# A change to a kernel

A Trainium2 kernel in raw Bass. Each change is traced through the code before it is run; then its result is given, and at the end why.

## The inputs

From the reference program:

~~~python
kernel_name = 'mk_adj_seq_d1_adj_128_027991'
_drawn_inputs = setup_inputs
def setup_inputs(seed: int = 0):
    np.random.seed(seed)
    _w = jnp.asarray
    def _rec_inputs():
        import jax
        import jax.numpy as jnp
        _gk = jax.random.key(seed)
        x = -0.003407 + 1.001 * jax.random.normal(jax.random.fold_in(_gk, 1), (3327, 128), jnp.float32)
        _a = jax.random.bernoulli(jax.random.fold_in(_gk, 2), 0.00120228, (3327, 3327))
        adj = _a.astype(jnp.int32)
        return x, adj
    x, adj = _rec_inputs()
    def _L0_gnn_setup():
        import jax, jax.numpy as jnp
        import numpy as np
        LAYER_IDX = 2
        T = 5
        K = 2
        EXP_DILATION = False
        QUANTILES = (0.25, 0.5, 0.75)
        SELF_RATIO = 0.5
        USE_SELF = True
        RESIDUAL = True
        key = jax.random.key(seed)
        kx, ka, kw = jax.random.split(key, 3)
        N, D = (1024, 128)
        x = jax.random.normal(kx, (N, D), dtype=jnp.float32)
        A = (jax.random.uniform(ka, (N, N)) < 0.05).astype(jnp.int32)
        W = jax.random.normal(kw, (D, D), dtype=jnp.float32) / np.sqrt(D).astype(np.float32)
        b = jnp.zeros((D,), dtype=jnp.float32)
        return {'x': x, 'A': A, 'W': W, 'b': b}
    _L0_gnn_all = _L0_gnn_setup()
    _L0_gnn_in = {k: v for k, v in _L0_gnn_all.items() if k in ('W', 'b', )}
    del _L0_gnn_all
    return {
        "x": x,
        "adj": adj,
        "L0_gnn_W": _L0_gnn_in["W"],
        "L0_gnn_b": _L0_gnn_in["b"],
    }
def setup_inputs(seed=0):
    import zlib
    import numpy as np
    out = dict(_drawn_inputs(seed))
    spreads = {'L0_gnn_b': (0.0, 0.1)}
    factors = {}
    for name, (base, spread) in spreads.items():
        noise = np.random.default_rng([zlib.crc32(name.encode()), seed]).standard_normal(out[name].shape)
        drawn = base * np.exp(spread * noise) if base else spread * noise
        out[name] = jnp.asarray(drawn.astype(out[name].dtype))
    for name, factor in factors.items():
        out[name] = (out[name] * factor).astype(out[name].dtype)
    return out
~~~

## The kernel

This version passes the check below. Parts that the changes do not touch are left out, as marked.

~~~python
from contextlib import ExitStack
import concourse.bass as bass
import numpy as np
from concourse import mybir
F32 = mybir.dt.float32
BF16 = mybir.dt.bfloat16
I32 = mybir.dt.int32
U32 = mybir.dt.uint32
ALU = mybir.AluOpType
ACT = mybir.ActivationFunctionType
AX = mybir.AxisListType
P = 128
D = 128
NT = 26
NP = NT * P
BLOCKS = ((0, 3), (3, 6), (6, 9), (9, 12), (12, 15), (15, 18), (18, 22), (22, 26))
COUNT_FIRST = (7, 12, 14, 18, 19)
NB = len(BLOCKS)
PAIRS = 3
ALONE = 2 * PAIRS
LAST = NB - 1
# ... lines 22 to 27 left out
SW = NP // STRIPS
HW = SW // 2
QW = SW // 4
QSTEP = 256
ID_BITS = 10
KEYS = 8
MID = 16
# ... lines 35 to 37 left out
NDUMMY = NB * P + MID
ROWS = DUMMY + NDUMMY
# ... lines 40 to 46 stand in the diff
def block_of(t):
    return next(b for b, (first, end) in enumerate(BLOCKS) if first <= t < end)
# ... lines 49 to 52 left out
def build(nc, N, x_table, xT_in, adj, wT_in, b, flag_rows, out):
    with ExitStack() as ctx:
        def sb(name, shape, dt):
            return ctx.enter_context(nc.sbuf_tensor(name, shape, dt))
        def psum(name, shape, dt=F32):
            return ctx.enter_context(nc.psum_tensor(name, shape, dt))
        def sem(name):
            return ctx.enter_context(nc.semaphore(name))
# ... lines 61 to 64 left out
        w_pool = sb("w_pool", [P, D], F32)
# ... lines 66 to 70 left out
        ident = sb("ident", [P, P], F32)
        ones_bf = sb("ones_bf", [P, P], BF16)
        ones_f = sb("ones_f", [P, P], F32)
        before, whole = [sb("before", [P, P], BF16)[:]], [sb("whole", [P, P], BF16)[:]]
# ... lines 75 to 83 left out
        dummy_row = sb("dummy_row", [P, NB + 1], F32)
# ... lines 85 to 115 left out
        bound_s = [sb(f"bound_s{i}", [P, 2], F32) for i in range(2)]
# ... lines 117 to 125 left out
        gath_s = [sb(f"gath_s{i}", [P, KEYS, D], F32) for i in range(2)]
# ... lines 127 to 130 left out
        pick = sb("pick", [P, 3, D], F32)
        a_low, a_sum = order[:, 0:4, :], pick[:, 0:2, :]
        agg = sb("agg", [P, NB, D], F32)
        spots = [sb(f"spots{i}", [P, 3 * P], F32) for i in range(2)]
        comb = [sb(f"comb{i}", [P, WIDE * P], F32) for i in range(2)]
        y_sb = sb("y_sb", [P, D], F32)
        res = [sb(f"res{i}", [P, WIDE, D], F32) for i in range(2)]
        mrec = sb("mrec", [MID, 35], F32)
        mwords = sb("mwords", [MID, 32], I32)
# ... lines 140 to 144 left out
        mtop = sb("mtop", [MID, MID], F32)
        mgone = sb("mgone", [MID, 3], F32)
# ... lines 147 to 165 stand in the diff
        bad = sb("bad", [P, NB + 2 * NT], F32)
        bad_t = sb("bad_t", [P, 2, NB], F32)
        places = sb("places", [P, NT, 2], F32)
        negative = sb("negative", [P, 2 * NT], F32)
        slow_sum = sb("slow_sum", [P, 1], F32)
        slow_n = sb("slow_n", [P, 1], I32)
# ... lines 172 to 184 left out
        late_spots = free[:, 0:4 * WIDE * P].rearrange("p (b r) -> p b r", b=4)
        mval = free[:, 4 * WIDE * P:5 * WIDE * P].rearrange("p (g m s) -> p g m s", g=2, m=MID)
# ... lines 187 to 189 left out
        msort = quads_a[:, 0, 0:2, :].rearrange("p g (m s) -> p g m s", s=8)
# ... lines 191 to 198 left out
        def late_at(b):
            return late_pairs[:, b - 2, :] if b < 4 else late_spots[:, b - 4, 0:rows_of(b)]
        ps_w = [[psum(f"ps_w{i}{h}", [P, 512]) for h in range(2)] for i in range(2)]
        ps_place = psum("ps_place", [P, 512])
        ps_out = [psum(f"ps_out{i}", [P, 512]) for i in range(2)]
        ps_comb = psum("ps_comb", [P, 512])
        ps_class = [bank[:, 0:NT].rearrange("p (t c) -> p t c", c=2) for bank in (ps_place, ps_out[1])]
        ps_mid = ps_w[0][0][:, 0:NB]
        ps_mT = ps_w[0][0][:, 256:512]
# ... lines 208 to 216 stand in the diff
        s_step = sem("vector_step")
        s_bzero = sem("bias_rows_cleared")
# ... lines 219 to 224 left out
        s_kept = sem("places_kept")
        s_class = sem("rows_classed")
        s_place = sem("places_counted")
        s_hot = sem("hot_ready")
        s_w = sem("words_filled")
        s_wread = sem("words_read")
        s_ismid = sem("mid_flags_ready")
        s_midsum = sem("mid_flags_summed")
# ... lines 233 to 238 stand in the diff
        s_rows = sem("rows_of_slots_ready")
        s_spots = sem("spots_ready")
        s_near = sem("distances_ready")
        s_spots_late = sem("late_spots_ready")
        s_pads = sem("pads_written")
        s_gath_a = sem("rows_a_gathered")
        s_gath_b = [sem(f"rows_b_gathered{i}") for i in range(2)]
        s_gath_s = [sem(f"rows_alone_gathered{i}") for i in range(2)]
# ... lines 247 to 259 stand in the diff
        s_scat = sem("mid_rows_added")
        s_mkeys = sem("mid_keys_ready")
        s_mspread = sem("mid_keys_spread")
        s_mdiag = sem("mid_weights_ready")
        s_mwide = sem("mid_weights_spread")
# ... lines 265 to 268 left out
        s_slps = sem("slow_count_in_psum")
# ... lines 270 to 273 left out
        s_mval = sem("mid_values_ready")
        s_magg = sem("mid_agg_ready")
        s_myps = sem("mid_y_in_psum")
        s_my = sem("mid_y_ready")
        s_slsum = sem("slow_summed")
        s_sln = sem("slow_count_ready")
# ... lines 280 to 290 left out
        def _(sp):
            def load(t):
                if t >= RING:
                    sp.wait_ge(s_sq, t - RING + 1)
                if t >= IN_FLIGHT:
                    u = t - IN_FLIGHT
                    sp.wait_ge(s_adj[u % RING], 16 * (u // RING + 1))
                sp.dma_start(adj_ring[t % RING][:], adj[t * P:(t + 1) * P, :]).then_inc(s_adj[t % RING], 16)
            def write_out(u):
                first, end = BLOCKS[u]
                sp.wait_ge(s_res, u + 1)
                sp.dma_start(out[first * P:end * P, :].rearrange("(t p) d -> p t d", p=P),
                             res[u % 2][:, 0:end - first, :]).then_inc(s_out[u], 16)
            for t in range(NT):
                load(t)
            sp.dma_start(xT[:, 0:EARLY * P], xT_in[:, 0:EARLY * P]).then_inc(s_xT, 16)
            sp.dma_start(xT[:, EARLY * P:NP], xT_in[:, EARLY * P:NP]).then_inc(s_xT_late, 16)
# ... lines 308 to 315 stand in the diff
                    sp.wait_ge(s_res, LAST + 1)
                else:
# ... lines 318 to 323 stand in the diff
                sp.wait_ge(s_out[LAST], 32)
                sp.wait_ge(s_scat, 16)
                sp.dma_start(flag_rows[0:NP].rearrange("(t p) -> p t", p=P), over_i[:],
                             allow_slow_non_contiguous=True).then_inc(s_slsc, 16)
                sp.wait_ge(s_slbad, 16 * (NB + 1))
                sp.dma_start(slow_row, flag_rows[0:N].rearrange("(a n) -> a n", a=1)).then_inc(s_slin, 16)
                sp.wait_ge(s_slin, 16)
                with sp.Fori(0, N) as r:
                    is_slow = sp.value_load(slow_row[0:1, bass.ds(r, 1)], min_val=0, max_val=1)
                    with sp.If(is_slow > 0):
                        sp.dma_start(a_row[:, 0:N], adj[bass.ds(r, 1), 0:N].broadcast_to([P, N])).then_inc(s_ra, 16)
                        sp.wait_ge(s_ro, 1)
                        sp.sem_clear(s_ro)
                        sp.dma_start(out[bass.ds(r, 1), :].rearrange("a d -> d a"), out_col[:],
                                     allow_slow_non_contiguous=True).then_inc(s_rw, 16)
                        sp.wait_ge(s_rw, 16)
                        sp.sem_clear(s_rw)
            for u in range(LAST):
                sp.wait_ge(s_out[u], 16)
            sp.wait_ge(s_out[LAST], 32)
            sp.wait_ge(s_scat, 16)
        @block.gpsimd
        def _(pool):
            steps = [0]
            def step(ins):
                steps[0] += 1
                ins.then_inc(s_pool_step, 1)
                pool.wait_ge(s_pool_step, steps[0])
# ... lines 352 to 380 left out
            numbers(meta[:, :, 1], [[P, NT]], 0, 0)
            step(numbers(meta[:, :, 2], [[0, NT]], 0, 1))
            nc.gpsimd.sem_inc(s_const, 1)
            step(nc.gpsimd.memset(ident[:], 0.0))
# ... lines 385 to 390 stand in the diff
            numbers(row_nos[:], [[1, WIDE * P]], 1, 0)
            numbers(row_base[:, 0:ALONE + 1], [[3 * P, ALONE + 1]], -1, 0)
            nc.gpsimd.memset(row_base[:, LAST:NB], float(BLOCKS[LAST][0] * P - 1))
            numbers(dummy_row[:], [[P, NB + 1]], DUMMY, 1)
# ... lines 395 to 404 left out
            nc.gpsimd.sem_inc(s_const, 1)
# ... lines 406 to 425 left out
            gather_alone(1)
            pool.wait_ge(s_midx, 1)
# ... lines 428 to 435 stand in the diff
            pool.wait_ge(s_my, 1)
# ... lines 437 to 442 stand in the diff
                flags = flag_rows.rearrange("(r a) -> r a", a=1)
                for c in range(NB + 1):
# ... lines 445 to 450 left out
        def _(act):
# ... lines 452 to 466 left out
            def write_pads(j):
                act.wait_ge(s_first, j - 1)
                nc.scalar.activation(gath_b[j % 2][:, KEYS - 2:KEYS, :], pads[:], ACT.Copy).then_inc(s_pads, 1)
            def comb_copy(b):
                n = rows_of(b)
                act.wait_ge(s_combps, b + 1)
                if b >= 2:
                    act.wait_ge(s_outps, b - 1)
                nc.scalar.activation(comb[b % 2][:, 0:n], ps_comb[:, 0:n], ACT.Copy).then_inc(s_comb, 1)
            def out_copy(b):
# ... lines 477 to 480 left out
                nc.scalar.activation(res[b % 2][:, 0:n, :], ps_out[b % 2][:, 0:n * D].rearrange("p (t d) -> p t d", d=D),
                                     ACT.Copy).then_inc(s_res, 1)
            def find_spots(b):
                at = late_at(b)
                act.wait_ge(s_rows, b // 2 + 1 if b < ALONE else b - PAIRS + 1)
                nc.scalar.activation(at, row_nos[:, 0:rows_of(b)], ACT.Square, bias=row_use[:, b:b + 1],
                                     scale=-1.0).then_inc(s_near, 1)
                act.wait_ge(s_near, b - 1)
                nc.scalar.activation(at, at, ACT.Relu, bias=ones_f[:, 0:1], scale=-1.0).then_inc(s_spots_late, 1)
# ... lines 490 to 494 left out
            for t in range(NT):
# ... lines 496 to 499 left out
                if t == 8:
                    act.wait_ge(s_vconst, 1)
                    for u in range(2):
                        last = nc.scalar.activation(mgath[:, u, :], mid_pads[:], ACT.Copy)
                    last.then_inc(s_mpads, 1)
# ... lines 505 to 509 left out
            find_spots(2)
            find_spots(3)
# ... lines 512 to 520 stand in the diff
            find_spots(7)
            out_copy(3)
# ... lines 523 to 527 left out
            nc.scalar.activation(mspots[:], row_nos[0:MID, :], ACT.Square, bias=mlast[:, 2:3],
                                 scale=-1.0).then_inc(s_mnear, 1)
            act.wait_ge(s_mnear, 1)
            nc.scalar.activation(mspots[:], mspots[:], ACT.Relu, bias=ones_f[0:MID, 0:1],
                                 scale=-1.0).then_inc(s_mspots, 1)
# ... lines 533 to 535 left out
            for sign in range(2):
                for u in range(2):
                    last = nc.scalar.activation(
                        mval[:, sign, :, u * 8:u * 8 + 8],
                        ps_mT[:, u * P:(u + 1) * P].rearrange("p (m s) -> p m s", s=8), ACT.Copy,
                        scale=-1.0 if sign else 1.0)
            last.then_inc(s_mval, 1)
# ... lines 543 to 551 stand in the diff
                                 ACT.Copy).then_inc(s_res, 1)
        @block.tensor
        def _(pe):
            def count_places(t):
                pe.wait_ge(s_class, t + 1)
                b = block_of(t)
                first = BLOCKS[b][0]
                at = place_of(t)
                nc.tensor.matmul(at, level_row, level[:, t, :], start=True, stop=False, skip_group_check=True)
                for u in range(first, t + 1):
                    up = before if u == t else whole
                    if b < ALONE:
                        six = b % 2
                        nc.tensor.matmul(at, up[0], classes[:, u, :], start=False, stop=False, skip_group_check=True)
                        last = nc.tensor.matmul(at[:, six:six + 1], up[1], classes[:, u, 1 - six:2 - six],
                                                start=False, stop=(u == t), skip_group_check=True)
                    else:
                        last = nc.tensor.matmul(at[:, 0:1], up[0], classes[:, u, 0:1], start=False, stop=(u == t),
                                                skip_group_check=True)
                last.then_inc(s_place, 1)
            def number_words(b):
                if b >= 2:
                    pe.wait_ge(s_wread, b - 1)
                for h in range(2):
                    part = slice(h * HW, (h + 1) * HW)
                    nc.tensor.matmul(ps_w[b % 2][h][:, 0:HW], unit_rows[:], word_no[:, part],
                                     start=True, stop=False, skip_group_check=True)
            def fill_words(t):
                b = block_of(t)
                end = t == last_tile(b)
                pe.wait_ge(s_hot, t + 1)
                for s in range(STRIPS):
                    for h in range(2):
                        first = s * SW + h * HW
                        last = nc.tensor.matmul(ps_w[b % 2][h][:, 0:HW], hot[t % 3][:, s, :],
# ... lines 587 to 591 left out
                last.then_inc(s_w, 1)
            def count_mid():
                pe.wait_ge(s_midsum, 1)
                nc.tensor.matmul(ps_mid, before[0], is_mid[:], start=True, stop=False, skip_group_check=True)
                nc.tensor.matmul(ps_mid[:, 1:NB], whole[0], mid_sum[:, 0:NB - 1], start=False, stop=True,
                                 skip_group_check=True).then_inc(s_mplace, 1)
            def collect_mid():
                pe.wait_ge(s_mhot, 1)
                for b in range(NB):
# ... lines 601 to 611 stand in the diff
                else:
                    pe.wait_ge(s_spots_late, b - 1)
                    at = late_at(b)
                if b >= 1:
                    pe.wait_ge(s_comb, b)
                nc.tensor.matmul(ps_comb[:, 0:rows_of(b)], agg[:, b, :], at, start=True, stop=True).then_inc(s_combps, 1)
            def own_part(b):
                first, end = BLOCKS[b]
# ... lines 620 to 626 left out
                if b == 1:
                    pe.wait_ge(s_kept, 1)
                if b >= 2:
                    pe.wait_ge(s_res, b - 1)
                bank = ps_out[b % 2]
# ... lines 632 to 637 left out
            def listed_part(b):
                first, end = BLOCKS[b]
                pe.wait_ge(s_comb, b + 1)
                for t in range(end - first):
                    last = nc.tensor.matmul(ps_out[b % 2][:, t * D:(t + 1) * D], comb[b % 2][:, t * P:(t + 1) * P],
                                            w_pool[:], start=False, stop=True, skip_group_check=True)
                last.then_inc(s_outps, 1)
            last_first, last_end = BLOCKS[LAST]
            def last_bank(t):
                return ps_out[1 - t // 2][:, t % 2 * D:t % 2 * D + D]
            def own_part_last():
                pe.wait_ge(s_res, LAST)
                for h in range(2):
                    nc.tensor.matmul(ps_out[1 - h][:, 0:2 * D], ones_bf[0:3 * SPACE, :],
                                     b_parts[:, 0:2, :].rearrange("p t d -> p (t d)"), start=True, stop=False,
                                     skip_group_check=True)
                for t in range(WIDE):
                    nc.tensor.matmul(last_bank(t), xT[:, (last_first + t) * P:(last_first + t + 1) * P], w_dense[:],
                                     start=False, stop=False, skip_group_check=True)
# ... lines 657 to 671 stand in the diff
                    pe.wait_ge(s_my, 1)
                for t in range(2 * h, 2 * h + 2):
# ... lines 674 to 683 stand in the diff
            pe.wait_ge(s_const, 1)
            count_places(0)
            for t in range(NT):
                if t + 1 < NT and t in COUNT_FIRST:
# ... lines 688 to 712 left out
            turn(5)
            pe.wait_ge(s_mkeys, 1)
# ... lines 715 to 742 stand in the diff
                pe.wait_ge(s_slin, 16)
                with pe.Fori(0, N) as r:
                    is_slow = pe.value_load(slow_row[0:1, bass.ds(r, 1)], min_val=0, max_val=1)
                    with pe.If(is_slow > 0):
                        pe.wait_ge(s_rc, 1)
                        pe.sem_clear(s_rc)
                        nc.tensor.matmul(ps_comb[:, 0:1], wT[:], comb_col[:], start=True, stop=True).then_inc(s_rp, 1)
        @block.vector
        def _(dve):
            v = nc.vector
            steps = [0]
            def did(ins):
                steps[0] += 1
                ins.then_inc(s_step, 1)
                return steps[0]
            def need(n):
                dve.wait_ge(s_step, n)
            def step(ins):
                need(did(ins))
# ... lines 762 to 770 left out
            def prepare():
# ... lines 772 to 791 left out
                dve.sem_inc(s_vconst, 1)
            def place_rows(t):
                dve.wait_ge(s_place, t + 1)
# ... lines 795 to 805 left out
                last.then_inc(s_hot, 1)
            def list_words(b):
# ... lines 808 to 813 left out
                dve.sem_inc(s_wread, 1)
            def find_keys(blocks):
# ... lines 816 to 820 left out
                v.tensor_scalar(is_mid[:, first:end], n, 11.0, 2.0, ALU.is_ge, ALU.mult).then_inc(s_ismid, 1)
# ... lines 822 to 862 left out
            def list_pair(j):
# ... lines 864 to 869 left out
                dve.sem_inc(s_idx_a, 1)
# ... lines 871 to 874 left out
                dve.sem_inc(s_idx_b, 1)
# ... lines 876 to 881 left out
                dve.sem_inc(s_rows, 1)
            def list_alone(i):
# ... lines 884 to 895 left out
                dve.sem_inc(s_rows, 1)
# ... lines 897 to 899 left out
            def place_mid():
                dve.wait_ge(s_mplace, 1)
                v.tensor_tensor(hot_mid[:], slot_code[:, 0:MID].unsqueeze(1).broadcast_to([P, NB, MID]),
                                ps_mid.unsqueeze(2).broadcast_to([P, NB, MID]), ALU.is_equal).then_inc(s_mhot, 1)
                did(v.tensor_scalar(bad_t[:, 1, :], ps_mid, float(MID - OUT_OF_CLASS), None, ALU.is_lt))
            def low_high(dst_lo, dst_hi, a, c):
                if dst_lo is not None:
                    last = v.tensor_tensor(dst_lo, a, c, ALU.min)
                if dst_hi is not None:
                    last = v.tensor_tensor(dst_hi, a, c, ALU.max)
                did(last)
            def layer_done():
                need(steps[0])
            def pool_a(j):
# ... lines 914 to 921 left out
                dve.sem_inc(s_agg_a, 1)
# ... lines 923 to 931 left out
            def merge_quads():
                A, B, S = quads_a, quads_b, merged
# ... lines 934 to 940 left out
            def merge_middle():
                S = merged
                low_high(S[:, 4:6, :], S[:, 6:8, :], S[:, 10:12, :], S[:, 0:2, :])
                layer_done()
            def pool_b_ends():
                S, T = merged, order
                v.tensor_tensor(T[:, 3, :], S[:, 3, :], S[:, 4, :], ALU.max)
                step(v.tensor_tensor(T[:, 0:3, :], S[:, 3:8:2, :], S[:, 4:9:2, :], ALU.min))
            def pool_b_picks(j):
                T = order
# ... lines 951 to 953 left out
                v.tensor_tensor(agg[hi, 2 * j, :], pick[hi, 0, :], pick[hi, 1, :], ALU.add)
                step(v.tensor_tensor(agg[lo, 2 * j + 1, :], pick[lo, 0, :], pick[lo, 1, :], ALU.add))
                dve.sem_inc(s_agg_b, 1)
            def gathered_b(j):
# ... lines 958 to 970 stand in the diff
                v.tensor_copy(res[LAST % 2][:, 2:4, :],
                              ps_out[0][:, 0:2 * D].rearrange("p (t d) -> p t d", d=D)).then_inc(s_res_late, 1)
            for t in range(NT):
# ... lines 974 to 995 left out
                if t == 12:
                    gathered_b(0)
                    sort_pairs(gath_b[0])
                    dve.sem_inc(s_first, 1)
# ... lines 1000 to 1008 left out
                if t == 19:
                    gathered_b(1)
                    sort_pairs(gath_b[1])
                    dve.sem_inc(s_first, 1)
# ... lines 1013 to 1022 left out
                if t == 23:
                    pool_a(2)
                    gathered_b(2)
                    sort_pairs(gath_b[0])
                    dve.sem_inc(s_first, 1)
# ... lines 1028 to 1036 stand in the diff
            list_alone(1)
            place_mid()
            pool_b_picks(2)
            S, T = merged, order
            gath = gath_s[0]
            pg = gath[:].rearrange("p (a c) d -> p a c d", c=2)
            pb = quads_b[:].rearrange("p q (h c) d -> p (q h) c d", c=2)
            qa = quads_a[:].rearrange("p q (h c) d -> p q h (c d)", h=2)
            qb = quads_b[:].rearrange("p q (h c) d -> p q h (c d)", h=2)
            n = mrec[:, 0:1]
# ... lines 1047 to 1059 stand in the diff
            need(g1)
            g2 = did(v.scalar_tensor_tensor(out=mgone[:, 1:2], in0=n, scalar=14.0, in1=mgone[:, 0:1], op0=ALU.is_ge,
                                            op1=ALU.add))
# ... lines 1063 to 1073 left out
            A, B = quads_a, quads_b
# ... lines 1075 to 1102 left out
            dve.sem_inc(s_mkeys, 1)
            counted = did(v.tensor_reduce(mcount[:], mfound[:], AX.X, ALU.add))
            need(both)
            did(v.tensor_tensor(T[:, 3:5, :], S[:, 3:6:2, :], S[:, 4:7:2, :], ALU.max))
# ... lines 1107 to 1150 stand in the diff
            bad_rows = bad[:, NB:].rearrange("p (t c) -> p t c", c=2)
            signs = negative[:].rearrange("p (t c) -> p t c", c=2)
            did(v.tensor_scalar(negative[:], places[:].rearrange("p t c -> p (t c)"), 0.0, None, ALU.is_lt))
            did(v.scalar_tensor_tensor(out=bad_t[:, 0, :], in0=counts, scalar=6.0, in1=valid[:], op0=ALU.is_ge,
# ... lines 1155 to 1159 left out
            v.scalar_tensor_tensor(out=bad_rows[:, first_alone:NT, :], in0=alone_rows,
                                   scalar=float(P - OUT_OF_CLASS), in1=signs[:, first_alone:NT, :],
                                   op0=ALU.is_ge, op1=ALU.mult)
            did(v.tensor_tensor(bad[:, 0:NB], bad_t[:, 0, :], bad_t[:, 1, :], ALU.subtract))
# ... lines 1164 to 1209 stand in the diff
                restart()
                step(v.tensor_copy(flag_t[:], dummy_row[:]))
                step(v.tensor_tensor(flag_t[:, 0:NB], rec[:, :, 1], rec[:, :, 2], ALU.add))
                step(v.tensor_tensor(flag_t[:, 0:NB], flag_t[:, 0:NB], dummy_row[:, 0:NB], ALU.subtract))
# ... lines 1214 to 1280 left out
    N = x.shape[0]
# ... lines 1282 to 1299 left out
    N = x.shape[0]
# ... lines 1301 to 1310 left out
~~~

## The check

Each version is built for the chip and then run in the instruction-level simulator with its race detector on. The run must end, and the outputs must be finite and agree with the reference within bounds. A version can fail by a data race, a semaphore race, a deadlock, NaN or inf, wrong values, a read of memory that it has not written, or a refusal by the build. The simulator fills memory that was never written with NaN and refuses most reads of bytes that still belong to an earlier tile.

## Change 1, to the kernel above

~~~diff
--- before.py
+++ after.py
@@ -40,7 +40,7 @@
 BIG = float(np.finfo(np.float32).max)
 THIRD_HALF = float(np.float32(0.5) * np.float32(1.0 / 3.0))
 UNIT = float(1 << ID_BITS)
-WARM = 24
+WARM = 12
 WARM_LATE = 3
 WIDE = 4
 EARLY = BLOCKS[3][1]
@@ -147,19 +147,20 @@
         mfound = sb("mfound", [MID, MID], F32)
         mcount = sb("mcount", [MID, 1], F32)
         mless2 = sb("mless2", [MID, 1], F32)
-        mvalid = sb("mvalid", [MID, 2], F32)
+        mvalid = sb("mvalid", [MID, 1], F32)
+        medge = sb("medge", [MID, 2], F32)
+        msign = sb("msign", [MID, 3], F32)
         mbad = sb("mbad", [MID, 1], F32)
         moff = sb("moff", [MID, 1], F32)
         mrow = sb("mrow", [MID, 1], U32)
         mlast = sb("mlast", [MID, 4], F32)
         mkeys = sb("mkeys", [MID, MID], F32)
-        mdiag = sb("mdiag", [MID, 2, MID], F32)
+        mweigh = sb("mweigh", [MID, 7], F32)
+        mdiag = sb("mdiag", [MID, 5, MID], F32)
         msel = sb("msel", [P, 2, 8], F32)
         midx_f = sb("midx_f", [P, 2], F32)
         midx = sb("midx", [P, 2], U32)
         mgath = sb("mgath", [P, 2, D], F32)
-        mwt = sb("mwt", [P, 4, MID], F32)
-        mscale = sb("mscale", [P, MID], F32)
         mpart = sb("mpart", [P, MID, 5], F32)
         maggT = sb("maggT", [P, MID], F32)
         my = sb("my", [MID, D], F32)
@@ -208,9 +209,8 @@
         ps_mrec = ps_w[0][1][0:MID, 0:35]
         ps_my = ps_w[0][1][0:MID, 128:128 + D]
         ps_slow = ps_place[:, 96:97]
-        ps_y = ps_w[1][0][:, 0:D]
         ps_mkeys = ps_place[:, 64:64 + MID]
-        ps_mn = ps_w[0][1][:, 256:256 + 2 * MID]
+        ps_mn = ps_w[0][1][:, 256:256 + 5 * MID].rearrange("p (q m) -> p q m", m=MID)
         s_const = sem("pool_constants_ready")
         s_vconst = sem("vector_constants_ready")
         s_pool_step = sem("pool_step")
@@ -233,6 +233,7 @@
         s_mplace = sem("mid_places_counted")
         s_mhot = sem("mid_hot_ready")
         s_mrec = sem("mid_rows_collected")
+        s_mcopy = sem("mid_rows_copied")
         s_idx_a = sem("indices_a_ready")
         s_idx_b = sem("indices_b_ready")
         s_idx_s = sem("indices_alone_ready")
@@ -247,13 +248,12 @@
         s_first = sem("slots_b_read")
         s_agg_a = sem("agg_a_ready")
         s_agg_b = sem("agg_b_ready")
-        s_agg_s = sem("agg_alone_ready")
-        s_picks = sem("last_values_picked")
+        s_agg_s = sem("agg_last_ready")
+        s_picks = sem("values_alone_picked")
         s_res_late = sem("last_half_of_out_ready")
         s_combps = sem("comb_in_psum")
         s_comb = sem("comb_ready")
-        s_yps = sem("last_sums_in_psum")
-        s_y = sem("last_sums_ready")
+        s_comb_late = sem("last_half_of_comb_ready")
         s_outps = sem("out_in_psum")
         s_res = sem("out_ready")
         s_out = [sem(f"out_written{b}") for b in range(NB)]
@@ -308,8 +308,6 @@
             sp.dma_start(b_col[:], b.rearrange("(d a) -> d a", a=1)).then_inc(s_b_in, 16)
             for u in range(LAST):
                 write_out(u)
-            sp.wait_ge(s_sln, 1)
-            n_slow = sp.value_load(slow_n[0:1, 0:1], min_val=0, max_val=N)
             for h in range(2):
                 at = (BLOCKS[LAST][0] + 2 * h) * P
                 if h == 0:
@@ -318,6 +316,8 @@
                     sp.wait_ge(s_res_late, 1)
                 sp.dma_start(out[at:at + 2 * P, :].rearrange("(t p) d -> p t d", p=P),
                              res[LAST % 2][:, 2 * h:2 * h + 2, :]).then_inc(s_out[LAST], 16)
+            sp.wait_ge(s_sln, 1)
+            n_slow = sp.value_load(slow_n[0:1, 0:1], min_val=0, max_val=N)
             with sp.If(n_slow > 0):
                 for u in range(LAST):
                     sp.wait_ge(s_out[u], 16)
@@ -385,6 +385,10 @@
             nc.gpsimd.affine_select(out=ident[:], in_=ident[:], compare_op=ALU.not_equal, fill=1.0, base=0,
                                     pattern=[[-1, P]], channel_multiplier=1)
             nc.gpsimd.memset(ones_f[:], 1.0)
+            for k in range(2):
+                nc.gpsimd.memset(medge[:, k:k + 1], 15.0 - 2 * k)
+            for k in range(3):
+                nc.gpsimd.memset(msign[:, k:k + 1], 1.0 if k == 1 else -1.0)
             numbers(slot_no[:], [[1, MID]], 0, 0)
             for s in range(STRIPS):
                 nc.gpsimd.memset(bit_mask[:, s:s + 1], (1 << (ID_BITS + s)) + (1 << ID_BITS) - 1)
@@ -428,8 +432,6 @@
             pool.wait_ge(s_mpads, 1)
             for u in range(2):
                 gather(mgath, midx, u, s_mgath)
-            pool.wait_ge(s_sln, 1)
-            n_slow = pool.value_load(slow_n[0:1, 0:1], min_val=0, max_val=N)
             for b in range(LAST):
                 pool.wait_ge(s_out[b], 16)
             pool.wait_ge(s_mrow, 1)
@@ -437,6 +439,8 @@
             nc.gpsimd.indirect_dma_start(
                 out, bass.IndirectOffsetOnAxis(ap=mrow[:], axis=0), my[:], None,
                 bounds_check=ROWS - 1, oob_is_err=True, compute_op=ALU.add).then_inc(s_scat, 16)
+            pool.wait_ge(s_sln, 1)
+            n_slow = pool.value_load(slow_n[0:1, 0:1], min_val=0, max_val=N)
             with pool.If(n_slow > 0):
                 pool.wait_ge(s_slsc, 16)
                 pool.wait_ge(s_slidx, 1)
@@ -512,9 +516,16 @@
             find_spots(4)
             find_spots(5)
             find_spots(6)
+            act.wait_ge(s_hot, NT)
+            for k in range(2):
+                last = nc.scalar.activation(places[:, k:NT:2, :], ps_class[k], ACT.Copy)
+            last.then_inc(s_kept, 1)
             comb_copy(1)
             out_copy(0)
             out_copy(1)
+            act.wait_ge(s_mrec, 1)
+            nc.scalar.activation(mrec[:], ps_mrec, ACT.Copy)
+            nc.scalar.activation(mwords[:], ps_mrec[:, 3:35], ACT.Copy, scale=UNIT).then_inc(s_mcopy, 1)
             comb_copy(2)
             out_copy(2)
             comb_copy(3)
@@ -543,9 +554,7 @@
             act.wait_ge(s_myps, 1)
             nc.scalar.activation(my[:], ps_my, ACT.Copy).then_inc(s_my, 1)
             act.wait_ge(s_combps, NB)
-            nc.scalar.activation(comb[LAST % 2][:, 0:P], ps_comb[:, 0:P], ACT.Copy).then_inc(s_comb, 1)
-            act.wait_ge(s_yps, 1)
-            nc.scalar.activation(y_sb[:], ps_y, ACT.Copy).then_inc(s_y, 1)
+            nc.scalar.activation(comb[LAST % 2][:, 0:2 * P], ps_comb[:, 0:2 * P], ACT.Copy).then_inc(s_comb, 1)
             act.wait_ge(s_outps, LAST + 1)
             act.wait_ge(s_out[LAST - 2], 16)
             nc.scalar.activation(res[LAST % 2][:, 0:2, :], ps_out[1][:, 0:2 * D].rearrange("p (t d) -> p t d", d=D),
@@ -601,11 +610,8 @@
                     last = nc.tensor.matmul(ps_mrec, hot_mid[:, b, :], rec[:, b, :], start=(b == 0), stop=(b == NB - 1))
                 last.then_inc(s_mrec, 1)
             def turn(b):
-                if b < ALONE:
-                    pe.wait_ge(s_agg_a, b // 2 + 1)
-                    pe.wait_ge(s_agg_b, b // 2 + 1)
-                else:
-                    pe.wait_ge(s_agg_s, b - ALONE + 1)
+                pe.wait_ge(s_agg_a, b // 2 + 1)
+                pe.wait_ge(s_agg_b, b // 2 + 1)
                 if b < 2:
                     pe.wait_ge(s_spots, b + 1)
                     at = spots[b][:]
@@ -657,15 +663,20 @@
             def keep_busy(n):
                 for _ in range(n):
                     nc.tensor.matmul(ps_w[1][1][:, 0:HW], ones_bf[:], sq_ring[0][:, 0:HW], start=True, stop=True)
-            def turn_last():
-                pe.wait_ge(s_comb, LAST)
+            def turn_alone():
+                pe.wait_ge(s_spots_late, ALONE - 1)
+                pe.wait_ge(s_comb, ALONE)
                 for k, part in enumerate((order[:, 1, :], pick[:, 0, :], pick[:, 1, :])):
                     pe.wait_ge(s_picks, k + 1)
-                    last = nc.tensor.matmul(ps_comb[:, 0:P], part, ident[:], start=(k == 0), stop=(k == 2))
+                    last = nc.tensor.matmul(ps_comb[:], part, late_at(ALONE), start=(k == 0), stop=(k == 2))
                 last.then_inc(s_combps, 1)
-            def weigh_last():
-                pe.wait_ge(s_comb, NB)
-                nc.tensor.matmul(ps_y, comb[LAST % 2][:, 0:P], w_pool[:], start=True, stop=True).then_inc(s_yps, 1)
+            def turn_last():
+                pe.wait_ge(s_spots_late, LAST - 1)
+                pe.wait_ge(s_comb, LAST)
+                pe.wait_ge(s_agg_s, 1)
+                for h, bank in enumerate((ps_comb, ps_w[1][0])):
+                    nc.tensor.matmul(bank[:, 0:2 * P], agg[:, LAST, :], late_spots[:, 3, 2 * h * P:(2 * h + 2) * P],
+                                     start=True, stop=True).then_inc(s_combps, 1)
             def long_part(h):
                 if h == 0:
                     pe.wait_ge(s_mspots, 1)
@@ -674,10 +685,12 @@
                     nc.tensor.matmul(last_bank(t), mspots[:, t * P:(t + 1) * P], my[:], start=False, stop=False,
                                      skip_group_check=True)
             def listed_part_last():
-                pe.wait_ge(s_spots_late, LAST - 1)
-                pe.wait_ge(s_y, 1)
                 for t in range(WIDE):
-                    last = nc.tensor.matmul(last_bank(t), late_spots[:, 3, t * P:(t + 1) * P], y_sb[:], start=False,
+                    if t == 0:
+                        pe.wait_ge(s_comb, NB)
+                    if t == 2:
+                        pe.wait_ge(s_comb_late, 1)
+                    last = nc.tensor.matmul(last_bank(t), comb[LAST % 2][:, t * P:(t + 1) * P], w_pool[:], start=False,
                                             stop=True, skip_group_check=True)
                     if t % 2:
                         last.then_inc(s_outps, 1)
@@ -715,28 +728,27 @@
             nc.tensor.matmul(ps_mkeys, spread[:], mkeys[:], start=True, stop=True).then_inc(s_mspread, 1)
             listed_part(5)
             own_part(6)
+            turn_alone()
             pe.wait_ge(s_mdiag, 1)
-            nc.tensor.matmul(ps_mn, ones_f[0:MID, :], mdiag[:].rearrange("p a m -> p (a m)"), start=True,
-                             stop=True).then_inc(s_mwide, 1)
-            turn(6)
+            nc.tensor.matmul(ps_w[0][1][:, 256:256 + 5 * MID], ones_f[0:MID, :],
+                             mdiag[:].rearrange("p q m -> p (q m)"), start=True, stop=True).then_inc(s_mwide, 1)
             listed_part(6)
-            pe.wait_ge(s_slsum, 1)
-            nc.tensor.matmul(ps_slow, ones_f[:], slow_sum[:], start=True, stop=False)
-            nc.tensor.matmul(ps_slow, ones_f[0:MID, :], mbad[:], start=False, stop=True).then_inc(s_slps, 1)
-            own_part_last()
             pe.wait_ge(s_mgath, 32)
             for u in range(2):
                 last = nc.tensor.transpose(ps_mT[:, u * P:(u + 1) * P], mgath[:, u, :], ident[:])
             last.then_inc(s_mT, 1)
+            own_part_last()
             keep_busy(WARM)
             pe.wait_ge(s_magg, 1)
             nc.tensor.matmul(ps_my, maggT[:], wT[:], start=True, stop=True).then_inc(s_myps, 1)
             keep_busy(WARM_LATE)
+            for h in range(2):
+                long_part(h)
             turn_last()
-            long_part(0)
-            weigh_last()
-            long_part(1)
             listed_part_last()
+            pe.wait_ge(s_slsum, 1)
+            nc.tensor.matmul(ps_slow, ones_f[:], slow_sum[:], start=True, stop=False)
+            nc.tensor.matmul(ps_slow, ones_f[0:MID, :], mbad[:], start=False, stop=True).then_inc(s_slps, 1)
             pe.wait_ge(s_sln, 1)
             n_slow = pe.value_load(slow_n[0:1, 0:1], min_val=0, max_val=N)
             with pe.If(n_slow > 0):
@@ -958,13 +970,19 @@
                 dve.wait_ge(s_gath_b[j % 2], KEYS * 16 * (j // 2 + 1))
             def pick_last():
                 S, T = merged, order
+                dve.wait_ge(s_combps, ALONE + 1)
                 v.tensor_tensor(T[:, 3:5, :], S[:, 3:6:2, :], S[:, 4:7:2, :], ALU.max)
-                v.tensor_tensor(T[:, 0:3, :], S[:, 3:8:2, :], S[:, 4:9:2, :], ALU.min).then_inc(s_picks, 1)
-                dve.wait_ge(s_picks, 1)
-                v.scalar_tensor_tensor(out=pick[:, 0, :], in0=T[:, 0, :], scalar=bound_s[1][:, 0:1],
-                                       in1=T[:, 3, :], op0=ALU.max, op1=ALU.min).then_inc(s_picks, 1)
+                step(v.tensor_tensor(T[:, 0:3, :], S[:, 3:8:2, :], S[:, 4:9:2, :], ALU.min))
+                first = did(v.scalar_tensor_tensor(out=pick[:, 0, :], in0=T[:, 0, :], scalar=bound_s[1][:, 0:1],
+                                                   in1=T[:, 3, :], op0=ALU.max, op1=ALU.min))
                 v.scalar_tensor_tensor(out=pick[:, 1, :], in0=T[:, 4, :], scalar=bound_s[1][:, 1:2],
-                                       in1=T[:, 2, :], op0=ALU.max, op1=ALU.min).then_inc(s_picks, 1)
+                                       in1=T[:, 2, :], op0=ALU.max, op1=ALU.min)
+                need(first)
+                step(v.tensor_tensor(pick[:, 2, :], pick[:, 0, :], T[:, 1, :], ALU.add))
+                v.tensor_tensor(agg[:, LAST, :], pick[:, 2, :], pick[:, 1, :], ALU.add).then_inc(s_agg_s, 1)
+            def copy_comb_half():
+                dve.wait_ge(s_combps, NB + 1)
+                v.tensor_copy(comb[LAST % 2][:, 2 * P:4 * P], ps_w[1][0][:, 0:2 * P]).then_inc(s_comb_late, 1)
             def copy_last_half():
                 dve.wait_ge(s_outps, LAST + 2)
                 dve.wait_ge(s_out[LAST - 2], 16)
@@ -1028,9 +1046,6 @@
                 if t == 24:
                     sort_quads()
                     merge_quads()
-            for k in range(2):
-                last = v.tensor_copy(places[:, k:NT:2, :], ps_class[k])
-            last.then_inc(s_kept, 1)
             merge_middle()
             pool_b_ends()
             list_words(7)
@@ -1047,13 +1062,10 @@
             flat = mcodes[:].rearrange("p w s -> p (w s)")
             dve.wait_ge(s_gath_s[0], KEYS * 16)
             did(v.tensor_tensor(pb[:, :, 0, :], pg[:, :, 0, :], pg[:, :, 1, :], ALU.min))
-            dve.wait_ge(s_mrec, 1)
-            step(v.tensor_copy(mrec[:], ps_mrec))
-            whole = did(v.tensor_scalar(mwords[:], mrec[:, 3:35], UNIT, None, ALU.mult))
+            dve.wait_ge(s_mcopy, 1)
             g1 = did(v.tensor_scalar(mgone[:, 0:1], n, 12.0, 5.0, ALU.is_ge, ALU.add))
             v.tensor_scalar(mless2[:], n, -2.0, None, ALU.add)
             pairs = did(v.tensor_tensor(pb[:, :, 1, :], pg[:, :, 0, :], pg[:, :, 1, :], ALU.max))
-            need(whole)
             coded = did(v.tensor_tensor(mcodes[:], mwords[:].unsqueeze(2).broadcast_to([MID, 32, STRIPS]),
                                         bit_mask[0:MID, :].unsqueeze(1).broadcast_to([MID, 32, STRIPS]),
                                         ALU.bitwise_and))
@@ -1107,44 +1119,72 @@
             need(counted)
             checked = did(v.scalar_tensor_tensor(out=mvalid[:, 0:1], in0=mcount[:], scalar=mgone[:, 2:3],
                                                  in1=mless2[:], op0=ALU.subtract, op1=ALU.is_equal))
-            v.tensor_scalar(mdiag[:, 0, :], ident[0:MID, 0:MID], n, None, ALU.mult)
             row = did(v.tensor_tensor(mlast[:, 0:1], mrec[:, 1:2], mrec[:, 2:3], ALU.add))
-            ends = did(v.tensor_tensor(T[:, 0:3, :], S[:, 3:8:2, :], S[:, 4:9:2, :], ALU.min))
+            v.tensor_tensor(T[:, 0:3, :], S[:, 3:8:2, :], S[:, 4:9:2, :], ALU.min).then_inc(s_picks, 1)
             need(checked)
-            scaled = did(v.tensor_scalar(mvalid[:, 1:2], mvalid[:, 0:1], THIRD_HALF, None, ALU.mult))
+            scaled = did(v.tensor_scalar(mweigh[:, 4:7], msign[:], mvalid[:, 0:1], THIRD_HALF, ALU.mult, ALU.mult))
             did(v.scalar_tensor_tensor(out=mbad[:], in0=n, scalar=11.0, in1=mvalid[:, 0:1], op0=ALU.is_ge,
                                        op1=ALU.subtract))
+            need(scaled)
+            fourth = did(v.scalar_tensor_tensor(out=mweigh[:, 0:4:2], in0=medge[:], scalar=n, in1=mweigh[:, 5:7],
+                                                op0=ALU.is_le, op1=ALU.mult))
             need(row)
             early = did(v.scalar_tensor_tensor(out=mlast[:, 1:2], in0=mlast[:, 0:1], scalar=float(BLOCKS[LAST][0] * P),
                                                in1=mvalid[:, 0:1], op0=ALU.is_lt, op1=ALU.mult))
             inside = did(v.scalar_tensor_tensor(out=mlast[:, 2:3], in0=mlast[:, 0:1],
                                                 scalar=float(1 - BLOCKS[LAST][0] * P), in1=mvalid[:, 0:1], op0=ALU.add,
                                                 op1=ALU.mult))
-            did(v.tensor_tensor(moff[:], mlast[:, 0:1], dummy_row[0:MID, NB:NB + 1], ALU.subtract))
-            need(ends)
-            did(v.scalar_tensor_tensor(out=pick[:, 0, :], in0=T[:, 0, :], scalar=bound_s[0][:, 0:1],
-                                       in1=T[:, 3, :], op0=ALU.max, op1=ALU.min))
-            need(scaled)
-            step(v.tensor_scalar(mdiag[:, 1, :], ident[0:MID, 0:MID], mvalid[:, 1:2], None, ALU.mult))
-            dve.sem_inc(s_mdiag, 1)
-            picked = did(v.scalar_tensor_tensor(out=pick[:, 1, :], in0=T[:, 4, :], scalar=bound_s[0][:, 1:2],
-                                                in1=T[:, 2, :], op0=ALU.max, op1=ALU.min))
-            need(early)
+            need(fourth)
+            weighed = did(v.tensor_tensor(mweigh[:, 1:4:2], mweigh[:, 5:7], mweigh[:, 0:4:2], ALU.subtract))
+            offset = did(v.tensor_tensor(moff[:], mlast[:, 0:1], dummy_row[0:MID, NB:NB + 1], ALU.subtract))
+            dve.wait_ge(s_picks, 1)
+            v.scalar_tensor_tensor(out=pick[:, 0, :], in0=T[:, 0, :], scalar=bound_s[0][:, 0:1],
+                                   in1=T[:, 3, :], op0=ALU.max, op1=ALU.min).then_inc(s_picks, 1)
+            need(weighed)
+            v.tensor_tensor(mdiag[:], ident[0:MID, 0:MID].unsqueeze(1).broadcast_to([MID, 5, MID]),
+                            mweigh[:, 0:5].unsqueeze(2).broadcast_to([MID, 5, MID]), ALU.mult).then_inc(s_mdiag, 1)
+            v.scalar_tensor_tensor(out=pick[:, 1, :], in0=T[:, 4, :], scalar=bound_s[0][:, 1:2],
+                                   in1=T[:, 2, :], op0=ALU.max, op1=ALU.min).then_inc(s_picks, 1)
+            need(max(early, offset))
             v.scalar_tensor_tensor(out=mrow[:], in0=moff[:], scalar=mlast[:, 1:2],
                                    in1=dummy_row[0:MID, NB:NB + 1], op0=ALU.mult, op1=ALU.add).then_inc(s_mrow, 1)
             need(inside)
             dve.sem_inc(s_mlast, 1)
-            need(picked)
-            summed = did(v.tensor_tensor(pick[:, 2, :], pick[:, 0, :], pick[:, 1, :], ALU.add))
             dve.wait_ge(s_mspread, 1)
             chosen = did(v.tensor_tensor(msel[:], ps_mkeys.rearrange("p (u c) -> p u c", c=8),
                                          own_slot[:].unsqueeze(1).broadcast_to([P, 2, 8]), ALU.mult))
-            need(summed)
-            v.tensor_tensor(agg[:, ALONE, :], pick[:, 2, :], T[:, 1, :], ALU.add).then_inc(s_agg_s, 1)
             need(chosen)
             chosen = did(v.tensor_reduce(midx_f[:], msel[:], AX.X, ALU.add))
             need(chosen)
             v.tensor_copy(midx[:], midx_f[:]).then_inc(s_midx, 1)
+            dve.wait_ge(s_gath_s[1], KEYS * 16)
+            pg = gath_s[1][:].rearrange("p (a c) d -> p a c d", c=2)
+            low_high(pb[:, :, 0, :], pb[:, :, 1, :], pg[:, :, 0, :], pg[:, :, 1, :])
+            layer_done()
+            low_high(qa[:, :, 0, :], qa[:, :, 1, :], qb[:, :, 0, :], qb[:, :, 1, :])
+            layer_done()
+            low_high(B[:, :, 1, :], B[:, :, 2, :], A[:, :, 1, :], A[:, :, 2, :])
+            layer_done()
+            low_high(S[:, 3:11:7, :], S[:, 1:9:7, :], B[:, 0, 1:3, :], B[:, 1, 1:3, :])
+            low_high(S[:, 11, :], None, A[:, 0, 3, :], A[:, 1, 3, :])
+            low_high(None, S[:, 0, :], A[:, 0, 0, :], A[:, 1, 0, :])
+            layer_done()
+            low_high(S[:, 4:6, :], S[:, 6:8, :], S[:, 10:12, :], S[:, 0:2, :])
+            layer_done()
+            dve.wait_ge(s_mval, 1)
+            for m in range(MID):
+                for sign in range(2):
+                    last = v.max(msort[:, sign, m, :], mval[:, sign, m, :])
+            did(last)
+            layer_done()
+            dve.wait_ge(s_mwide, 1)
+            v.tensor_tensor(mpart[:, :, 0:4].rearrange("p m (s c) -> p s m c", c=2), msort[:, :, :, 4:6],
+                            ps_mn[:, 0:4, :].rearrange("p (s c) m -> p s m c", c=2), ALU.mult)
+            did(v.tensor_tensor(mpart[:, :, 4], msort[:, 1, :, 7], ps_mn[:, 4, :], ALU.mult))
+            layer_done()
+            v.tensor_reduce(maggT[:], mpart[:], AX.X, ALU.add).then_inc(s_magg, 1)
+            pick_last()
+            dve.wait_ge(s_kept, 1)
             counts = rec[:, :, 0]
             first_alone = BLOCKS[ALONE][0]
             pair_rows, alone_rows = places[:, 0:first_alone, :], places[:, first_alone:NT, :]
@@ -1164,46 +1204,10 @@
             layer_done()
             did(v.tensor_tensor(over_i[:], bad_rows[:, :, 0], bad_rows[:, :, 1], ALU.add))
             v.tensor_reduce(slow_sum[:], bad[:], AX.X, ALU.add).then_inc(s_slsum, 1)
-            dve.wait_ge(s_gath_s[1], KEYS * 16)
-            pg = gath_s[1][:].rearrange("p (a c) d -> p a c d", c=2)
-            low_high(pb[:, :, 0, :], pb[:, :, 1, :], pg[:, :, 0, :], pg[:, :, 1, :])
-            layer_done()
-            low_high(qa[:, :, 0, :], qa[:, :, 1, :], qb[:, :, 0, :], qb[:, :, 1, :])
-            dve.wait_ge(s_mwide, 1)
-            did(v.tensor_copy(mscale[:], ps_mn[:, MID:2 * MID]))
-            layer_done()
-            low_high(B[:, :, 1, :], B[:, :, 2, :], A[:, :, 1, :], A[:, :, 2, :])
-            for q, (edge, op) in enumerate(((13.0, ALU.is_ge), (13.0, ALU.is_lt), (15.0, ALU.is_lt), (15.0, ALU.is_ge))):
-                last = v.scalar_tensor_tensor(out=mwt[:, q, :], in0=ps_mn[:, 0:MID], scalar=edge,
-                                              in1=mscale[:], op0=op, op1=ALU.mult)
-            did(last)
-            layer_done()
+            copy_comb_half()
+            copy_last_half()
             dve.wait_ge(s_slps, 1)
             v.tensor_copy(slow_n[:], ps_slow).then_inc(s_sln, 1)
-            low_high(S[:, 3:11:7, :], S[:, 1:9:7, :], B[:, 0, 1:3, :], B[:, 1, 1:3, :])
-            low_high(S[:, 11, :], None, A[:, 0, 3, :], A[:, 1, 3, :])
-            low_high(None, S[:, 0, :], A[:, 0, 0, :], A[:, 1, 0, :])
-            layer_done()
-            low_high(S[:, 4:6, :], S[:, 6:8, :], S[:, 10:12, :], S[:, 0:2, :])
-            layer_done()
-            dve.wait_ge(s_mval, 1)
-            for m in range(MID):
-                for sign in range(2):
-                    last = v.max(msort[:, sign, m, :], mval[:, sign, m, :])
-            did(last)
-            layer_done()
-            for q, (sign, at, part) in enumerate(((1, 4, 0), (1, 5, 1), (0, 5, 2), (0, 4, 3))):
-                if sign:
-                    v.scalar_tensor_tensor(out=mpart[:, :, q], in0=msort[:, 1, :, at], scalar=-1.0,
-                                           in1=mwt[:, part, :], op0=ALU.mult, op1=ALU.mult)
-                else:
-                    v.tensor_tensor(mpart[:, :, q], msort[:, 0, :, at], mwt[:, part, :], ALU.mult)
-            did(v.scalar_tensor_tensor(out=mpart[:, :, 4], in0=msort[:, 1, :, 7], scalar=-1.0,
-                                       in1=mscale[:], op0=ALU.mult, op1=ALU.mult))
-            layer_done()
-            v.tensor_reduce(maggT[:], mpart[:], AX.X, ALU.add).then_inc(s_magg, 1)
-            pick_last()
-            copy_last_half()
             dve.wait_ge(s_sln, 1)
             n_slow = dve.value_load(slow_n[0:1, 0:1], min_val=0, max_val=N)
             with dve.If(n_slow > 0):
~~~

### Trace

1. Hunks in order.
 - WARM becomes 12.
 - `mvalid` shrinks; `medge`, `msign`, `mweigh` are new; `mdiag` becomes [16,5,16]; `mwt` and `mscale` go.
 - `ps_y` goes; `ps_mn` becomes 80 columns of ps_w[0][1].
 - `s_mcopy` and `s_comb_late` are new; `s_yps` and `s_y` go.
 - SP and Pool move the `s_sln` wait after the last writes and the scatter.
 - Pool fills `medge` and `msign`.
 - ACT takes over the `places` copy and the `mrec`/`mwords` copies, drops `y_sb`, and copies half of the last comb.
 - PE gains `turn_alone`, a two-bank `turn_last`, a changed `listed_part_last` and a new tail order.
 - DVE reorders picks, weights, the second alone block, flags and final copies.

2. Space. Removed per partition: mwt 256 B and mscale 64 B. Added: mdiag grows by 192 B, plus mweigh 28, medge 8, msign 12. Growth is negligible or negative. `256 + 5*16 = 336` stays below 512, so `ps_mn` stays in one bank.

3. Pool constants. `medge` = [15, 13] and `msign` = [-1, 1, -1]. The memsets sit beside `memset(ones_f[:], 1.0)`, before `dummy_row` and the later `sem_inc(s_const, 1)`. A sequencer increment alone is not a completion signal. Are they complete by then? `ones_f` and `dummy_row` stand in the same stretch, and DVE's use of `dummy_row` needs the same cover. The closing step lies in lines 395 to 404, left out, so this is not fully shown.

4. Does ACT read `places` too early? `act.wait_ge(s_hot, NT)` needs all 26 `place_rows`, each behind `s_place`, so both ps_class banks are final. The next PE writer of ps_out[1] is `own_part(1)`, which does `pe.wait_ge(s_kept, 1)`; `ps_mkeys` in ps_place comes later on PE. ACT reaches this after find_spots(6), which needs `s_rows` 4. DVE passes its tile loop without `s_kept`, as the old `s_kept` increment itself came after that loop. DVE's new `dve.wait_ge(s_kept, 1)` precedes the flags. No cycle or bank conflict appears.

5. `mrec` on ACT. After `s_mrec` ACT reads ps_w[0][1] twice and increments `s_mcopy` on the second copy; the Trainium skill's PSUM page says the ScalarE queue is strict FIFO, though FIFO issue alone does not state completion. The file already covers pairs this way (`last.then_inc(s_mpads, 1)`). The scale 1024 is a power of two, so mwords holds the same integers. The next PE write to that bank, ps_mn, waits for `s_mdiag`, which DVE produces after `s_mcopy`.
 Can this wait lock ACT? It stands before comb_copy(2), so PE must reach `collect_mid` without comb_copy(2), that is before turn(3) (`pe.wait_ge(s_comb, 3)`) and listed_part(2). Lines 688 to 712, which place collect_mid, are left out. The printed lines show that DVE runs place_mid before pool_b_picks(2), so the mid flags do not need turn(4). Undecided, and no fault is visible.

6. Weights. Let s = valid × THIRD_HALF. `mweigh[4:7]` = [-s, s, -s]. `fourth` gives index 0 = (15 <= n)·s and index 2 = (13 <= n)·(-s). `weighed` gives index 1 = s·(n < 15) and index 3 = -s·(n < 13). In mpart, sign 0 takes places 4 and 5 with indices 0 and 1; sign 1 takes 4 and 5 with 2 and 3; the last term is msort[1][7]·(-s). The old five terms were: sign 1 at 4 with n>=13 negated, at 5 with n<13 negated, sign 0 at 5 with n<15, at 4 with n>=15, and -msort[1][7]·scale. They are identical.
 `need(scaled)`, `need(fourth)` and `need(weighed)` separate the steps. Patterns have three free dimensions and each instruction has one PSUM input.

7. Block 6. `s_picks` 1 follows the min that writes T[0:3]; 2 and 3 follow pick 0 and pick 1. `turn_alone` accumulates T1 + pick0 + pick1 into 512 columns of ps_comb against late_spots index 2, the same sum the old `agg[:, ALONE]` held. `s_spots_late` >= 5 is find_spots 2 to 6; `s_comb` >= 6 is comb_copy(5). `s_combps` becomes 7, which comb_copy(6) expects.

8. Could `pick_last` overwrite T or pick under PE? `dve.wait_ge(s_combps, ALONE + 1)` = 7 comes first. Sorting gath_s[1] rewrites S; the last read of S was covered by `dve.wait_ge(s_picks, 1)`. Inside pick_last, the step on pick 2 also follows pick 1, so agg[:, 7] is complete when `s_agg_s` reaches 1.

9. Last block. `turn_last` needs s_comb 7, s_agg_s 1 and s_spots_late 6, then writes ps_comb and ps_w[1][0], raising s_combps to 8 and 9. ACT waits 8 and copies columns 0:256, raising s_comb to 8. DVE waits 9 and copies 256:512. comb[1] was last read by listed_part(5), earlier on PE, where matmuls complete in order. ps_w[1][0]'s words were read by list_words(7) on DVE, before s_agg_s. keep_busy writes only ps_w[1][1].
 listed_part_last waits s_comb 8 for t = 0 and s_comb_late for t = 2; s_outps reaches 8 and 9, the values ACT and DVE wait for. The two copies read ps_out[1] and ps_out[0].

10. Is there a cycle in the tail? PE transposes, then own_part_last (`s_res` 7), then s_magg. In the passing order own_part_last preceded the transposes, so ACT's out_copy(6) cannot depend on them. DVE's s_magg needs mval from the transposes and s_mwide from PE, both earlier. s_my then releases long_part; turn_last needs s_agg_s, made just after s_magg. DVE's copy_comb_half and copy_last_half follow; PE then does ps_slow and DVE converts it. It is acyclic.

11. Removed waits. PE no longer waits `s_slsum` before the transposes. ps_mT's bank had its ps_mid readers finished before `s_midx`, hence before s_mgath. ps_mn is read on DVE before s_magg, and ps_my is written after it. ps_mkeys is read before s_slsum, which guards ps_slow; mbad is also earlier. Pool's scatter keeps the `s_out` waits, `s_mrow` and `s_my`; last-block rows are sent to dummies by `mlast[:, 1:2]`, so the SP writes do not meet it. The slow path keeps `s_sln` on each engine.

12. Weighing. The riskiest new access is the ACT read of mrec ahead of comb_copy(2), whose PE counterpart is unprinted; the bank itself is closed by `dve.wait_ge(s_mcopy, 1)` before s_mdiag. If something fails, a deadlock there is likeliest. The printed counts all agree, so a pass is forecast.

Verdict before the run: it passes the check (chance of passing: 81 in 100).

### Result

The version passed the check. It also gave the right result on a Trainium2 chip.

## Why change 1 passed

A near version failed with a data race:

~~~text
PsumBankConflict: PSUM bank conflict (core 0): Activation READ(ps_out1) and the earlier DVE READ(ps_out1) both use PSUM bank 6, partitions 0-31, and nothing orders them: the earlier instruction is DVE instruction #279 and engine Activation is only synchronized with DVE instructions through #270.
[cut]
~~~

From that version to this one:

~~~diff
--- before.py
+++ after.py
@@ -517,5 +517,5 @@
             find_spots(5)
             find_spots(6)
-            act.wait_ge(s_place, NT)
+            act.wait_ge(s_hot, NT)
             for k in range(2):
                 last = nc.scalar.activation(places[:, k:NT:2, :], ps_class[k], ACT.Copy)
@@ -1137,5 +1137,5 @@
             need(fourth)
             weighed = did(v.tensor_tensor(mweigh[:, 1:4:2], mweigh[:, 5:7], mweigh[:, 0:4:2], ALU.subtract))
-            did(v.tensor_tensor(moff[:], mlast[:, 0:1], dummy_row[0:MID, NB:NB + 1], ALU.subtract))
+            offset = did(v.tensor_tensor(moff[:], mlast[:, 0:1], dummy_row[0:MID, NB:NB + 1], ALU.subtract))
             dve.wait_ge(s_picks, 1)
             v.scalar_tensor_tensor(out=pick[:, 0, :], in0=T[:, 0, :], scalar=bound_s[0][:, 0:1],
@@ -1146,5 +1146,5 @@
             v.scalar_tensor_tensor(out=pick[:, 1, :], in0=T[:, 4, :], scalar=bound_s[0][:, 1:2],
                                    in1=T[:, 2, :], op0=ALU.max, op1=ALU.min).then_inc(s_picks, 1)
-            need(early)
+            need(max(early, offset))
             v.scalar_tensor_tensor(out=mrow[:], in0=moff[:], scalar=mlast[:, 1:2],
                                    in1=dummy_row[0:MID, NB:NB + 1], op0=ALU.mult, op1=ALU.add).then_inc(s_mrow, 1)
~~~

The easiest place to break was the `places` copy, moved from DVE to ACT. `ps_class` views `ps_place` and `ps_out[1]`, and the message shows that DVE reads `ps_out1` too; its likely reader is `place_rows`, whose printed wait is `s_place`.

The near version gave ACT only `act.wait_ge(s_place, NT)`. That shows PE finished counting, but leaves ACT unordered with DVE's reads. The message names this: `Activation READ(ps_out1)` against an earlier `DVE READ(ps_out1)`, bank 6, DVE instruction #279, with ACT synchronized only through #270. That #279 belongs to `place_rows` is likely but not shown, since its body is unprinted.

`act.wait_ge(s_hot, NT)` closes it, because `place_rows` raises `s_hot` from its end (`last.then_inc(s_hot, 1)`). The rule is in the message and the Trainium skill's PSUM page: two engines on one bank and quadrant collide, read against read included. Before the change DVE made this copy itself.

The version also has `need(max(early, offset))`. `offset` is issued after `early`, so the near version's `need(early)` did not cover the write of `moff` that the `mrow` instruction reads. The printed part of the message does not show that pair; its effect alone is not run.

The trace in hindsight. Step 4 decided it: it quoted `act.wait_ge(s_hot, NT)` and found no bank conflict. Its reason, "so both ps_class banks are final", covers PE's writes only; the near version waited for those too and still failed. What mattered was the end of DVE's reads. The trace did not examine `need(max(early, offset))`, the wait that covers `moff`. Step 12 called the `mrec` read the riskiest access; the near run failed on `ps_out1` instead.



Steps 3 and 5 rested on left-out lines. The pass settles step 5's open deadlock doubt for this build and step 3's doubt about the constants for the simulator; the separate chip result was also right.

To carry over. When a PSUM read moves from one engine to another, check that its wait covers the last read by every other engine of that bank and quadrant, as well as the last matmul write.
